# A change to a kernel

A Trainium2 kernel in raw Bass. Each change is traced through the code before it is run; then its result is given, and at the end why.

## The inputs

From the reference program:

~~~python
kernel_name = 'mk_xattn_ffn_d1_seqx_r4_c6ec25'
~~~

The reference program's inputs, by name, type and shape:

~~~text
x: float32 [16, 128, 256]
ctx_1024: float32 [16, 128, 256]
L0_xattn_wqg: float32 [256]
L0_xattn_bqg: float32 [256]
L0_xattn_wkg: float32 [256]
L0_xattn_bkg: float32 [256]
L0_xattn_wvg: float32 [256]
L0_xattn_bvg: float32 [256]
L0_xattn_wql: float32 [256]
L0_xattn_bql: float32 [256]
L0_xattn_wkl: float32 [256]
L0_xattn_bkl: float32 [256]
L0_xattn_wvl: float32 [256]
L0_xattn_bvl: float32 [256]
L0_xattn_wp: float32 [256]
L0_xattn_bp: float32 [256]
L0_ffn_gate_w: float32 [256, 8]
L0_ffn_w1: float32 [8, 256, 1024]
L0_ffn_b1: float32 [8, 1024]
L0_ffn_w2: float32 [8, 1024, 256]
L0_ffn_b2: float32 [8, 256]
~~~

## The kernel

This version passes the check below. Parts that the changes do not touch are left out, as marked.

~~~python
from contextlib import ExitStack
import concourse.bass as bass
from concourse import mybir
ALU = mybir.AluOpType
ACT = mybir.ActivationFunctionType
AX = mybir.AxisListType
F32 = mybir.dt.float32
I32 = mybir.dt.int32
BF16 = mybir.dt.bfloat16
F16 = mybir.dt.float16
P = 128
EPS = 1e-5
BIG = 3.0e38
PARAMS = 20
def after(eng, sem, value):
    if value > 0:
        eng.wait_ge(sem, value)
def xattn_moe_kernel(nc, x, ctx_in, ctx_t, q_rows, ck, vcol, bias9, gate, w1, b1x, w2, out):
    T, _, D = x.shape
    E = w1.shape[0]
    C = D // P
# ... lines 22 to 24 left out
    HD = D // NH
    TOKENS = T * P
    NB = 2 * TOKENS // P + E - 1
    ROWS = TOKENS + P
# ... lines 29 to 31 left out
    NV = 4
    xn_dram = nc.dram_tensor("xn_rows", (ROWS, D + E), F32, kind="Internal").ap()
    with ExitStack() as ctx:
        def sb(name, shape, dt=F32):
            return ctx.enter_context(nc.sbuf_tensor(name, shape, dt))
        def sem(name):
            return ctx.enter_context(nc.semaphore(name))
        PIECE = 1024
        HALF = 2 * PIECE
        SLOT = 4 * PIECE
        SPARE = E
# ... lines 43 to 47 left out
        wsq = sb("wsq", [P, 3 * E])
# ... lines 49 to 58 left out
        XR = sb("XR", [P, 2 * HALF])
        X = XR[:, 0:T * D].rearrange("p (t d) -> p t d", t=T)
        XS = XR[:, :].rearrange("p (n x) -> p n x", n=2)
        XW = [XS[:, n, :].bitcast(F16).rearrange("p (c r f) -> p c r f", c=C, r=2) for n in range(2)]
# ... lines 63 to 75 left out
        xn = early(NV, D)
        xnT = early(C, P)
# ... lines 78 to 87 left out
        qu = att(2, D)
        pr = att(2, 4, HD)
        aT = att(C, P)
        vT = att(NV, NH, P)
        rows = shared[0:1, 2 * 2 * D:2 * 2 * D + 4 * D]
        rout = carver(shared)
        mask = rout(2, T * E)
        mk = [mask[:, n, :].rearrange("p (t e) -> p t e", e=E) for n in range(2)]
        tmpA = rout(T, E)
        tmpB = rout(T, E)
# ... lines 98 to 101 left out
        sel = rout(T)
# ... lines 103 to 107 left out
        XG = rout(3, D + E)
# ... lines 109 to 113 left out
        iotaBX = shared[:, 6400:6400 + NB * T].bitcast(F16).rearrange("p (b t) -> p b t", b=NB)
        scale_row = shared[0:1, 7024:7024 + P]
# ... lines 116 to 119 left out
        ident = sb("ident", [P, P])
# ... lines 121 to 126 left out
        GW = sb("GW", [P, C, E])
        vcols = sb("vcols", [P, 2 * NH + C])
        half = sb("half", [P, 1])
        eps = sb("eps", [P, 1])
        b1sq = sb("b1sq", [P, E, FC])
        st6 = sb("st6", [P, 2, 2, 6])
        mv1 = sb("mv1", [P, T, 2])
        rs1 = sb("rs1", [P, T])
        mv2 = sb("mv2", [P, 2, 2])
        rs2 = sb("rs2", [P, 2, 2])
# ... lines 137 to 139 left out
        iotaE = sb("iotaE", [P, E])
        iota8 = sb("iota8", [P, E])
        iotaB128 = sb("iotaB128", [P, NB])
        iotaR = sb("iotaR", [P, P], F16)
        eyeE = sb("eyeE", [P, E, E])
# ... lines 145 to 147 left out
        m12 = sb("m12", [P, 2, T])
# ... lines 149 to 164 left out
        slot_of = sb("slot_of", [P, NB])
        wslot = sb("wslot", [P, NB], I32)
        tv = sb("tv", [P, NB])
        row_of = sb("row_of", [P, NB], I32)
        picks = sb("picks", [P, 2, E])
        w_of = sb("w_of", [P, NB])
        idle = sb("idle", [P, 1])
        ps = [ctx.enter_context(nc.psum_tensor(f"bank{n}", [P, 512], F32)) for n in range(8)]
        pS = [ps[n][:, 0:4 * HD].rearrange("p (c g e) -> p c g e", c=C, g=2) for n in range(2)]
        ex = [ps[n][:, 4 * HD:8 * HD].rearrange("p (a e) -> p a e", e=HD) for n in range(2)]
        QW = ps[2][:, :].rearrange("p (g d) -> p g d", g=2)
        QB = ps[3][:, :].rearrange("p (g d) -> p g d", g=2)
# ... lines 177 to 187 stand in the diff
        pY = [ps[4][:, 0:D], ps[5][:, 0:D]]
        pGT = ps[6][:, 0:D].rearrange("p (c n) -> p c n", c=C)
        x_in = [sem(f"x_in{n}") for n in range(5)]
        c_in = [sem(f"c_in{n}") for n in range(NV)]
        vt_in = [sem(f"vt_in{n}") for n in range(NV)]
        rows_in, v_in, g_in, b1_in, bias_in = (sem("rows_in"), sem("v_in"), sem("g_in"), sem("b1_in"), sem("bias_in"))
        w_in = [sem(f"w_in{n}") for n in range(4)]
        bias_cut, bias_placed, bias_zero = sem("bias_cut"), sem("bias_placed"), sem("bias_zero")
        w1s_in = [sem(f"w1s_in{n}") for n in range(2)]
        par_in = [sem(f"par_in{n}") for n in range(3)]
        zero_out = sem("zero_out")
        xn_out = [sem(f"xn_out{n}") for n in range(NV)]
        x1_out = sem("x1_out")
        filled, made, eye_step = sem("filled"), sem("made"), sem("eye_step")
        spread, wp_ok = sem("spread"), sem("wp_ok")
        kw_in, kb_in = sem("kw_in"), sem("kb_in")
        b1sq_ok, gram_ok, diag_ok, trace_ok = sem("b1sq_ok"), sem("gram_ok"), sem("diag_ok"), sem("trace_ok")
        gram2_ok, trace2_ok = sem("gram2_ok"), sem("trace2_ok")
        wsum_mm, scale_step, scale1_ok = sem("wsum_mm"), sem("scale_step"), sem("scale1_ok")
        wsum2_mm, scale2_step, scale2_ok = sem("wsum2_mm"), sem("scale2_step"), sem("scale2_ok")
        st1a, st1, rs1a, rs1_ok = sem("st1a"), sem("st1"), sem("rs1a"), sem("rs1_ok")
        st2a, st2, rs2a, rs2b, rs2_ok = sem("st2a"), sem("st2"), sem("rs2a"), sem("rs2b"), sem("rs2_ok")
        qmul, q_ok, kmul, k_ok = sem("qmul"), sem("q_ok"), sem("kmul"), sem("k_ok")
        s_ok, max_ok, exp_ok, inv_ok, pr_ok = sem("s_ok"), sem("max_ok"), sem("exp_ok"), sem("inv_ok"), sem("pr_ok")
        vt_ok, at_ok, as_ok, o_ok, x1_ok = sem("vt_ok"), sem("at_ok"), sem("as_ok"), sem("o_ok"), sem("x1_ok")
        xn_ok, xt_ok, xts_ok, l_ok = sem("xn_ok"), sem("xt_ok"), sem("xts_ok"), sem("l_ok")
        route = sem("route")
        gap_ok, gate_exp, mask_ok, rank_ok = sem("gap_ok"), sem("gate_exp"), sem("mask_ok"), sem("rank_ok")
        v_ok, ohr_ok, table_mm, tok_ok = sem("v_ok"), sem("ohr_ok"), sem("table_mm"), sem("tok_ok")
        perm_ok, wslot_ok, comb_ok, comb_out = sem("perm_ok"), sem("wslot_ok"), sem("comb_ok"), sem("comb_out")
        comb_step, den_ok = sem("comb_step"), sem("den_ok")
        high_ok, low_ok, param_ok, b2_ok = sem("high_ok"), sem("low_ok"), sem("param_ok"), sem("b2_ok")
        gelu_set = sem("gelu_set")
        xg_ok = [sem(f"xg_ok{n}") for n in range(3)]
        pick_ok, got_w, xh_ok = sem("pick_ok"), sem("got_w"), sem("xh_ok")
        gt_ok, gts_ok, h_ok, hb_ok, gelu_ok, hi_ok, lo_ok, y_ok, ys_ok, added = (
            sem("gt_ok"), sem("gts_ok"), sem("h_ok"), sem("hb_ok"), sem("gelu_ok"), sem("hi_ok"), sem("lo_ok"),
            sem("y_ok"), sem("ys_ok"), sem("added"))
        waited_sp, waited_act = sem("waited_sp"), sem("waited_act")
        FIRST, LAST = -2, T + 4
        CONVERTED = 4 * E
        MADE = 10
        FETCH = (0, 1, 2, 4, 5, 6, 8, 9, 10, 12, 13, 14, 15, 16, 17, 18)
        PRODUCT = (3, 4, 5, 7, 8, 9, 11, 12)
        SUMS1 = 14
        def rs1_calls(t):
            return 1 if t == 0 else 2 + t // 4
# ... lines 235 to 247 left out
        def _(sp):
# ... lines 249 to 316 left out
            sp.wait_ge(added, 16 * NB)
        @block.gpsimd
        def _(pool):
            pool.dma_start(vcols[:, :], vcol).then_inc(v_in, 16)
            pool.dma_start(GW[:, :, :].rearrange("p c e -> p (c e)"), gate).then_inc(g_in, 16)
            pool.dma_start(EXPP[:, :, :], b1x).then_inc(b1_in, 16)
            pool.wait_ge(filled, 11)
            pool.affine_select(out=ident[:, :], in_=ident[:, :], compare_op=ALU.not_equal, fill=1.0, base=0,
                               pattern=[[-1, P]], channel_multiplier=1).then_inc(made, 1)
            pool.affine_select(out=notri[:, :], in_=notri[:, :], compare_op=ALU.is_ge, fill=-1.0, base=-1,
                               pattern=[[1, P]], channel_multiplier=-1).then_inc(made, 1)
            pool.iota(iotaE[:, :], pattern=[[1, E]], base=-E, channel_multiplier=0,
                      allow_small_or_imprecise_dtypes=True).then_inc(made, 1)
            pool.iota(iota8[:, :], pattern=[[1, E]], base=0, channel_multiplier=0,
                      allow_small_or_imprecise_dtypes=True).then_inc(made, 1)
            pool.iota(slotno[:, :], pattern=[[0, 1]], base=0, channel_multiplier=1,
                      allow_small_or_imprecise_dtypes=True).then_inc(made, 1)
            pool.iota(tokid[:, :, :], pattern=[[0, 2], [P, T]], base=-TOKENS, channel_multiplier=1,
# ... lines 335 to 341 stand in the diff
                    after(pool, xn_ok, t - 1)
                    pool.tensor_tensor(inv, var, eps[:, :], ALU.add).then_inc(rs2a, 1)
                    pool.wait_ge(rs2a, t + 1)
                    pool.tensor_tensor(inv, inv, half[:, :], ALU.pow).then_inc(rs2b, 1)
                    pool.wait_ge(rs2b, t + 1)
                    pool.tensor_scalar(nmr, mean, inv, -1.0, ALU.mult, ALU.mult).then_inc(rs2_ok, 1)
                t = i + 2
                if 0 <= t < T:
                    pool.wait_ge(c_in[t % NV], 16 * (t // NV + 1))
# ... lines 351 to 353 left out
                    after(pool, s_ok, t - 1)
                    c = CX[:, t % NV, :].rearrange("p (o d) -> p o d", o=1).broadcast_to([P, 2, D])
                    pool.tensor_tensor(k[:, t % 2], c, KW, ALU.mult).then_inc(kmul, 1)
# ... lines 357 to 359 left out
                    pool.tensor_tensor(k[:, t % 2], k[:, t % 2], KB, ALU.add).then_inc(k_ok, 1)
# ... lines 361 to 363 left out
            calls = [0]
            def factors(a, b):
                calls[0] += 1
                inv = rs1[:, a:b]
                pool.wait_ge(st1, b)
                pool.tensor_tensor(inv, mv1[:, a:b, 1:2].rearrange("p t o -> p (t o)"),
# ... lines 370 to 389 stand in the diff
                .then_inc(comb_step, 1)
            pool.wait_ge(comb_step, 1)
            pool.tensor_tensor(tmpB, tmpB, mk[0], ALU.add).then_inc(comb_step, 1)
            pool.wait_ge(comb_step, 2)
            pool.wait_ge(den_ok, 2)
            pool.tensor_tensor(comb, tmpB, den.rearrange("p (t o) -> p t o", o=1).broadcast_to([P, T, E]), ALU.mult)\
                .then_inc(comb_ok, 1)
            pool.wait_ge(tok_ok, 1)
            pool.wait_ge(zero_out, 32)
            pool.wait_ge(comb_out, 16)
            for n in range(NV):
# ... lines 401 to 413 stand in the diff
                    pool.wait_ge(ys_ok, b + 1)
                    pool.indirect_dma_start(out=out,
# ... lines 416 to 421 stand in the diff
            act.dma_start(KW.rearrange("p g d -> p (g d)"), ck[:, 0:2 * D]).then_inc(kw_in, 16)
# ... lines 423 to 429 stand in the diff
                    after(act, o_ok, t)
                    act.activation(aT, pAT, ACT.Copy).then_inc(as_ok, 1)
                t = i
                if 0 <= t < T:
                    n = t % 2
                    act.wait_ge(max_ok, t + 1)
# ... lines 436 to 453 stand in the diff
                    for h in range(NH):
                        act.activation(vT[:, t % NV, h, :], vT[:, t % NV, h, :], ACT.Identity,
# ... lines 456 to 462 stand in the diff
                               scale=scales).then_inc(high_ok, 1)
            def params(src, dst):
# ... lines 465 to 477 stand in the diff
            act.wait_ge(scale1_ok, 3)
            act.wait_ge(perm_ok, 1)
            act.wait_ge(bias_placed, 16 * 3)
            act.wait_ge(bias_zero, 3)
            for n in range(NV):
                act.wait_ge(xn_out[n], 16 * (T // NV))
            held = {"src": bass.ds(act.value_load(perm[0:1, 1:2], min_val=0, max_val=E - 1), 1)}
# ... lines 485 to 503 stand in the diff
                        held["dst"] = held["src"]
                        held["src"] = bass.ds(act.value_load(perm[0:1, g + 2:g + 3], min_val=0, max_val=E - 1), 1)
                    act.wait_ge(low_ok, i)
                    high(u, held["src"], held["dst"], wscale[:, u // 2, held["src"]])
                    if u == 0:
                        params(held["src"], held["dst"])
                    if u == 1:
                        biases(held["src"], held["dst"])
                b = i
                if 0 <= b < NB:
                    n = b % 2
                    after(act, y_ok, b - 1)
# ... lines 516 to 526 left out
                if 0 <= b:
                    act.wait_ge(y_ok, b + 1)
                    after(act, added, 16 * (b - 1))
                    act.wait_ge(got_w, b + 1)
                    act.activation(Y[:, b % 2, :], pY[b % 2], ACT.Copy, scale=w_of[:, b:b + 1]).then_inc(ys_ok, 1)
        @block.vector
        def _(dve):
            def col(a):
                return a.rearrange("p (e o) -> p e o", o=1).broadcast_to([P, E, E])
            def stats(t):
                dve.bn_stats(st6[:, 0, t % 2, :], X[:, t, :]).then_inc(st1a, 1)
            def aggregate(t):
                dve.wait_ge(st1a, t + 1)
                dve.bn_aggr(mv1[:, t, :], st6[:, 0, t % 2, :]).then_inc(st1, 1)
# ... lines 541 to 574 left out
            def power_of(cols, step, first):
# ... lines 576 to 578 left out
                dve.wait_ge(step, first + 1)
                dve.tensor_scalar(bits, bits, -1.0, float(0x5F000000), ALU.mult, ALU.add).then_inc(step, 1)
                dve.wait_ge(step, first + 2)
                dve.tensor_scalar(bits, bits, 0x7F800000, None, ALU.bitwise_and).then_inc(step, 1)
                dve.wait_ge(step, first + 3)
                dve.tensor_scalar(winv[:, cols], bits, -1.0, float(0x7F000000), ALU.mult, ALU.add).then_inc(step, 1)
            up, down = wpow2[:, :].bitcast(F32), winv[:, :].bitcast(F32)
            def scales_of_first():
# ... lines 587 to 589 left out
                dve.scalar_tensor_tensor(out=wsum[:, E:2 * E], in0=wsum[:, 0:E], scalar=float(D), in1=wsum[:, E:2 * E],
                                         op0=ALU.mult, op1=ALU.add).then_inc(scale_step, 1)
                dve.wait_ge(scale_step, 2)
                power_of(slice(0, 2 * E), scale_step, 2)
                dve.tensor_scalar(wscale[:, 0, :], up[:, 0:E], WSCALE, None, ALU.mult).then_inc(scale1_ok, 1)
                dve.tensor_scalar(EXPP[:, :, HSC], up[:, E:2 * E], WSCALE, None, ALU.mult).then_inc(scale1_ok, 1)
                dve.wait_ge(scale_step, 6)
                dve.tensor_scalar(EXPP[:, :, HUN], down[:, 0:E], 1.0 / (WSCALE * XSCALE), None, ALU.mult)\
                   .then_inc(scale1_ok, 1)
            def scales_of_second():
# ... lines 600 to 603 left out
                dve.tensor_scalar(wscale[:, 1, :], up[:, 2 * E:], WSCALE, None, ALU.mult).then_inc(scale2_ok, 1)
                dve.scalar_tensor_tensor(out=y_scale[:, :], in0=up[:, 2 * E:], scalar=WSCALE * WSCALE,
                                         in1=up[:, E:2 * E], op0=ALU.mult, op1=ALU.mult).then_inc(scale2_ok, 1)
                dve.wait_ge(scale2_step, 5)
                dve.scalar_tensor_tensor(out=y_unscale[:, :], in0=down[:, 2 * E:], scalar=1.0 / (WSCALE * WSCALE),
                                         in1=down[:, E:2 * E], op0=ALU.mult, op1=ALU.mult).then_inc(scale2_step, 1)
# ... lines 610 to 621 stand in the diff
                    after(dve, exp_ok, 4 * (t - 1))
# ... lines 623 to 645 stand in the diff
                    traces(PRODUCT.index(i - 1) // 4)
                if i == SUMS1 + 1:
                    scales_of_first()
                if i == 3:
                    dve.wait_ge(b1_in, 16)
                    dve.tensor_tensor(b1sq[:, :, :], EXPP[:, :, 0:FC], EXPP[:, :, 0:FC], ALU.mult).then_inc(b1sq_ok, 1)
                    dve.wait_ge(b1sq_ok, 1)
                    dve.tensor_reduce(wsq[:, E:2 * E], b1sq[:, :, :], AX.X, ALU.add).then_inc(b1sq_ok, 1)
                if 0 <= t < T:
# ... lines 655 to 657 left out
                    dve.wait_ge(wp_ok, 1)
                    after(dve, at_ok, t - 1)
                    dve.wait_ge(zero_out, 32)
                    for c in range(C):
                        dve.scalar_tensor_tensor(out=pr[:, n, 2 * c:2 * c + 2, :], in0=ex[n][:, 2 * c:2 * c + 2, :],
                                                 scalar=vcols[:, 2 * NH + c:2 * NH + c + 1],
# ... lines 664 to 670 stand in the diff
                    dve.wait_ge(x1_ok, t + 1)
                    after(dve, st2, t - 1)
# ... lines 673 to 680 stand in the diff
                steps[0] += 1
                dve.wait_ge(route, steps[0])
# ... lines 683 to 707 stand in the diff
            back = pBack.rearrange("p (e t) -> p e t", t=T)
            chain(dve.tensor_tensor_scan(tmpC.rearrange("p e t -> p (e t)"), segm[:, :, :].rearrange("p e t -> p (e t)"),
                                         pCount, 0.0, ALU.mult, ALU.add))
            last = tmpC[:, :, T - 1:T].rearrange("p e o -> p (e o)")
            chain(dve.tensor_scalar(cnt_i[:, :], last, float(P - 1), None, ALU.add))
            dve.wait_ge(gate_exp, 1)
            dve.tensor_scalar(den, ew, 1.0, None, ALU.add).then_inc(den_ok, 1)
            chain(dve.tensor_scalar(cnt_blk[:, :], cnt_i[:, :], -P, None, ALU.bitwise_and))
            dve.wait_ge(den_ok, 1)
            dve.reciprocal(den, den).then_inc(den_ok, 1)
            chain(dve.tensor_tensor(key[:, :], cnt_blk[:, :], iotaE[:, :], ALU.subtract))
            beside(dve.memset(permf[:, 0:1], float(SPARE)))
            chain(dve.tensor_tensor(gt, row(key[:, :]), col(key[:, :]), ALU.is_gt))
# ... lines 721 to 727 left out
            beside(dve.tensor_reduce(permf[:, 1:E + 1], eqm, AX.X, ALU.add))
            chain(dve.tensor_tensor(tmpA.rearrange("p t e -> p e t"), back, tmpD, ALU.add))
            dve.tensor_copy(perm[:, :], permf[:, :]).then_inc(perm_ok, 1)
            chain(dve.tensor_tensor(picked, mask, tmpA.rearrange("p t e -> p (t e)").rearrange("p (o x) -> p o x", o=1)
                                    .broadcast_to([P, 2, T * E]), ALU.mult))
            with nc.allow_low_precision(reason="whole numbers"):
                chain(dve.tensor_reduce(posi[:, :], picked.rearrange("p n (t e) -> p (n t) e", e=E), AX.X, ALU.add))
            beside(dve.tensor_scalar(blk_i[:, :], posi[:, :], 7, None, ALU.arith_shift_right))
            chain(dve.tensor_scalar(slot_i[:, :], posi[:, :], P - 1, None, ALU.bitwise_and))
            beside(dve.tensor_copy(blk_h[:, :], blk_i[:, :]))
            chain(dve.tensor_copy(slot_f[:, :], slot_i[:, :]))
            N2 = 2 * T
            tokens = tokid[:, :, :].rearrange("p n t -> p (n t)")
# ... lines 741 to 746 stand in the diff
                              ALU.mult).then_inc(v_ok, 1)
            for t in range(N2):
                dve.tensor_scalar(ohR[:, t, :], iotaR[:, :], slot_f[:, t:t + 1], None, ALU.is_equal).then_inc(ohr_ok, 1)
            dve.wait_ge(table_mm, N2)
            chain(dve.tensor_scalar(tv[:, :], pTok, 0.0, slotno[:, 0:1], ALU.is_ge, ALU.mult))
            dve.scalar_tensor_tensor(out=row_of[:, :], in0=pTok, scalar=float(TOKENS), in1=tv[:, :],
                                     op0=ALU.add, op1=ALU.add).then_inc(tok_ok, 1)
            def low(n, src, dst, scales):
                dve.scalar_tensor_tensor(out=whole(piece(dst, n, 1)), in0=whole(piece(src, n)), scalar=scales,
                                         in1=whole(piece(dst, n, 0)), op0=ALU.mult, op1=ALU.subtract).then_inc(low_ok, 1)
            scales_of_second()
            held = {"src": bass.ds(dve.value_load(perm[0:1, 1:2], min_val=0, max_val=E - 1), 1)}
            spare_slot = slice(SPARE, SPARE + 1)
# ... lines 760 to 762 left out
            def slots_of_blocks():
# ... lines 764 to 773 left out
                dve.tensor_scalar(wslot[:, :], slot_of[:, :], float(SPARE), None, ALU.add).then_inc(wslot_ok, 1)
            for i in range(-1, NB + 1):
                b = i + 1
                if b < NB:
                    dve.wait_ge(xh_ok, b + 1)
                    after(dve, h_ok, 2 * (b - 1))
                    dve.scalar_tensor_tensor(out=XT[:, b % 2, 1], in0=pGT, scalar=XSCALE, in1=XT[:, b % 2, 0],
                                             op0=ALU.mult, op1=ALU.subtract).then_inc(gts_ok, 1)
# ... lines 782 to 791 left out
                if 0 <= b < NB:
# ... lines 793 to 795 left out
                    for m in range(2):
# ... lines 797 to 801 left out
                        dve.scalar_tensor_tensor(out=hb[:, part, :], in0=pHT[n][m],
# ... lines 803 to 805 left out
                                                 op0=ALU.mult, op1=ALU.add).then_inc(hb_ok, 1)
                        if m == 0:
                            dve.wait_ge(xg_ok[b % 3], 16 * (b // 3 + 1))
# ... lines 809 to 816 left out
                    dve.tensor_reduce(w_of[:, b:b + 1], picks[:, n, :], AX.X, ALU.add).then_inc(got_w, 1)
                    for m in range(2):
                        part = slice(4 * m, 4 * m + 4)
                        dve.wait_ge(hi_ok, 2 * b + (m + 1))
                        dve.scalar_tensor_tensor(out=hT[:, n, 1, part, :], in0=hf[:, part, :],
                                                 scalar=par[:, HSC:HSC + 1], in1=hT[:, n, 0, part, :],
                                                 op0=ALU.mult, op1=ALU.subtract).then_inc(lo_ok, 1)
        @block.tensor
        def _(pe):
            def squares(to, w):
                pe.wait_ge(w_in[w % 4], 16 * (w // 4 + 1))
                for j in range(2 * PIECE // P):
                    at = (w // E) * HALF + j * P
                    cols = Wtop[:, w % E, at:at + P, 1:2].rearrange("p x o -> p (x o)")
                    mm = pe.matmul(to, cols, cols, start=(j == 0), stop=(j == 2 * PIECE // P - 1))
                return mm
            def keep_busy(to, n):
# ... lines 834 to 851 stand in the diff
                    pe.wait_ge(k_ok, t + 1)
                    after(pe, pr_ok, 2 * (t - 1))
                    for c in range(C):
                        for g in range(2):
                            for h in range(2):
                                ch = slice(c * P + h * HD, c * P + (h + 1) * HD)
# ... lines 858 to 871 stand in the diff
                    after(pe, x1_ok, t)
                    if t == 0:
                        pe.wait_ge(bias_placed, 16 * 3)
                    pe.matmul(pO, ones3[:, :], B2[:, E, :], start=True, stop=False)
                    for h in range(NH):
# ... lines 877 to 922 stand in the diff
                    pe.wait_ge(xg_ok[b % 3], 16 * (b // 3 + 1))
                    after(pe, gts_ok, b)
                    for c in range(C):
                        mm = pe.transpose(pGT[:, c, :], XG[:, b % 3, c * P:(c + 1) * P], ident[:, :])
                    mm.then_inc(gt_ok, 1)
# ... lines 928 to 930 left out
                elif b >= 4:
                    if b == 4:
                        pe.wait_ge(wslot_ok, 1)
                    slot = bass.ds(pe.value_load(wslot[0:1, b:b + 1], min_val=0, max_val=E), 1)
                b = i
                if 0 <= b < NB:
                    n = b % 2
                    if b < 4:
                        pe.wait_ge(low_ok, 2)
                        first = Wh[:, SPARE, 0:4 * PIECE].rearrange("p (c r f) -> p c r f", c=C, r=2)
                    else:
                        pe.wait_ge(w1s_in[n], 16 * ((b - 4) // 2 + 1))
                        first = XW[n]
                    pe.wait_ge(gts_ok, b + 1)
                    after(pe, hb_ok, 2 * (b - 1))
                    for m in range(2):
                        for f in range(4 * m, 4 * m + 4):
                            for c in range(C):
                                for w, v in ((0, 0), (0, 1), (1, 0)):
                                    mm = pe.matmul(pHT[n][m][:, f % 4, :], first[:, c, w, f * P:(f + 1) * P],
                                                   XT[:, n, v, c, :], start=(c == 0 and w == 0 and v == 0),
                                                   stop=(c == C - 1 and w == 1))
                        mm.then_inc(h_ok, 1)
# ... lines 954 to 968 left out
def kernel(**inputs):
# ... lines 970 to 975 left out
    T, N, D = x.shape
# ... lines 977 to 980 left out
    E, _, F = w1.shape
# ... lines 982 to 1010 left out
~~~

## The check

Each version is built for the chip and then run in the instruction-level simulator with its race detector on. The run must end, and the outputs must be finite and agree with the reference within bounds. A version can fail by a data race, a semaphore race, a deadlock, NaN or inf, wrong values, a read of memory that it has not written, or a refusal by the build. The simulator fills memory that was never written with NaN and refuses most reads of bytes that still belong to an earlier tile.

## Change 1, to the kernel above

~~~diff
--- before.py
+++ after.py
@@ -177,11 +177,12 @@
         pAT = ps[4][:, 0:D].rearrange("p (c d) -> p c d", c=C)
         pO = ps[5][:, 0:D]
         pL = ps[6][:, 0:T * E].rearrange("p (t e) -> p t e", e=E)
-        pXT = ps[6][:, 2 * P:2 * P + D].rearrange("p (c n) -> p c n", c=C)
+        pXT = [ps[n][:, 2 * P:2 * P + D].rearrange("p (c n) -> p c n", c=C) for n in (6, 3)]
+        pLast = ps[3][:, 0:2 * E].rearrange("p (t e) -> p t e", e=E)
         pBack = ps[5][:, 0:T * E]
         pCount = ps[5][:, T * E:2 * T * E]
         pGram = ps[7][:, :].rearrange("p (e f) -> p e f", f=P)
-        pGram2 = [ps[n][:, 0:P] for n in range(4)]
+        pGram2 = [ps[n][:, 0:P] for n in range(3)]
         pSum = ps[7][:, 0:3 * E]
         pTok = ps[4][:, 0:NB]
         pHT = [[ps[2 * n + m][:, :].rearrange("p (c n) -> p c n", n=P) for m in range(2)] for n in range(2)]
@@ -335,7 +336,7 @@
                       allow_small_or_imprecise_dtypes=True).then_inc(made, 1)
             def attention(i):
                 t = i - 2
-                if 0 <= t < T:
+                if 0 <= t < T - 2:
                     n = t % 2
                     var, mean, inv, nmr = mv2[:, n, 1:2], mv2[:, n, 0:1], rs2[:, n, 0:1], rs2[:, n, 1:2]
                     pool.wait_ge(st2, t + 1)
@@ -370,20 +371,21 @@
                                    eps[:, :].broadcast_to([P, b - a]), ALU.add).then_inc(rs1a, 1)
                 pool.wait_ge(rs1a, calls[0])
                 pool.tensor_tensor(inv, inv, half[:, :].broadcast_to([P, b - a]), ALU.pow).then_inc(rs1_ok, 1)
-            for i in range(FIRST, LAST):
+            for i in range(FIRST, T):
                 attention(i)
-                if i == T - 2:
-                    pool.iota(iotaB128[:, :], pattern=[[P, NB]], base=0, channel_multiplier=0,
-                              allow_small_or_imprecise_dtypes=True).then_inc(made, 1)
-                    pool.iota(iotaR[:, :], pattern=[[1, P]], base=0, channel_multiplier=0,
-                              allow_small_or_imprecise_dtypes=True).then_inc(made, 1)
-                    pool.iota(eyeE[:, :, :], pattern=[[1, E], [-1, E]], base=0, channel_multiplier=0,
-                              allow_small_or_imprecise_dtypes=True).then_inc(eye_step, 1)
-                    pool.wait_ge(eye_step, 1)
-                    pool.tensor_scalar(eyeE[:, :, :], eyeE[:, :, :], 0.0, None, ALU.is_equal).then_inc(made, 1)
-                if i == T - 1:
-                    pool.iota(iotaBX, pattern=[[1, NB], [0, 2 * T]], base=0, channel_multiplier=0,
-                              allow_small_or_imprecise_dtypes=True).then_inc(made, 1)
+            pool.iota(iotaR[:, :], pattern=[[1, P]], base=0, channel_multiplier=0,
+                      allow_small_or_imprecise_dtypes=True).then_inc(made, 1)
+            pool.iota(iotaB128[:, :], pattern=[[P, NB]], base=0, channel_multiplier=0,
+                      allow_small_or_imprecise_dtypes=True).then_inc(made, 1)
+            pool.iota(eyeE[:, :, :], pattern=[[1, E], [-1, E]], base=0, channel_multiplier=0,
+                      allow_small_or_imprecise_dtypes=True).then_inc(eye_step, 1)
+            pool.wait_ge(eye_step, 1)
+            pool.tensor_scalar(eyeE[:, :, :], eyeE[:, :, :], 0.0, None, ALU.is_equal).then_inc(made, 1)
+            for t in range(T - 2, T):
+                pool.wait_ge(rs2a, t + 1)
+                pool.tensor_tensor(rs2[:, t % 2, 0:1], rs2[:, t % 2, 0:1], half[:, :], ALU.pow).then_inc(rs2b, 1)
+            pool.iota(iotaBX, pattern=[[1, NB], [0, 2 * T]], base=0, channel_multiplier=0,
+                      allow_small_or_imprecise_dtypes=True).then_inc(made, 1)
             pool.wait_ge(mask_ok, 1)
             pool.wait_ge(gate_exp, 1)
             pool.tensor_tensor(tmpB, mk[1], ew.rearrange("p (t o) -> p t o", o=1).broadcast_to([P, T, E]), ALU.mult)\
@@ -401,13 +403,6 @@
                 pool.wait_ge(xn_out[n], 16 * (T // NV))
             pool.wait_ge(x1_out, 16 * T)
             for i in range(-2, NB + 2):
-                b = i + 2
-                if b < NB:
-                    after(pool, gt_ok, b - 2)
-                    after(pool, got_w, b - 2)
-                    pool.indirect_dma_start(out=XG[:, b % 3, :], out_offset=None, in_=xn_dram,
-                                            in_offset=bass.IndirectOffsetOnAxis(ap=row_of[:, b:b + 1], axis=0))\
-                        .then_inc(xg_ok[b % 3], 16)
                 b = i - 2
                 if 0 <= b:
                     after(pool, added, 16 * b)
@@ -416,6 +411,13 @@
                                             out_offset=bass.IndirectOffsetOnAxis(ap=row_of[:, b:b + 1], axis=0),
                                             in_=Y[:, b % 2, :], in_offset=None, compute_op=ALU.add,
                                             bounds_check=ROWS - 1, oob_is_err=True).then_inc(added, 16)
+                b = i + 2
+                if b < NB:
+                    after(pool, gt_ok, b - 2)
+                    after(pool, got_w, b - 2)
+                    pool.indirect_dma_start(out=XG[:, b % 3, :], out_offset=None, in_=xn_dram,
+                                            in_offset=bass.IndirectOffsetOnAxis(ap=row_of[:, b:b + 1], axis=0))\
+                        .then_inc(xg_ok[b % 3], 16)
         @block.scalar
         def _(act):
             act.dma_start(rows, q_rows).then_inc(rows_in, 16)
@@ -423,7 +425,19 @@
             act.dma_start(KB.rearrange("p g d -> p (g d)"), ck[:, 2 * D:4 * D]).then_inc(kb_in, 16)
             act.wait_ge(v_in, 16)
             act.activation(vcols[:, 2 * NH:], vcols[:, 2 * NH:], ACT.Copy, scale=2.0).then_inc(wp_ok, 1)
-            for i in range(FIRST, LAST):
+            def normalised(t):
+                if 0 <= t < T - 2:
+                    act.wait_ge(rs2_ok, t + 1)
+                    after(act, xn_out[t % NV], 16 * (t // NV))
+                    after(act, xt_ok, t - NV + 1)
+                    act.activation(xn[:, t % NV, :], X[:, t, :], ACT.Identity, bias=rs2[:, t % 2, 1:2],
+                                   scale=rs2[:, t % 2, 0:1]).then_inc(xn_ok, 1)
+            def transposed(t):
+                if 0 <= t < T:
+                    act.wait_ge(xt_ok, t + 1)
+                    after(act, l_ok, t)
+                    act.activation(xnT, pXT[t >= T - 2], ACT.Copy).then_inc(xts_ok, 1)
+            for i in range(FIRST, T + 2):
                 t = i - 1
                 if 0 <= t < T:
                     act.wait_ge(at_ok, t + 1)
@@ -436,18 +450,12 @@
                     for a in range(4):
                         act.activation(ex[n][:, a, :], pS[n][:, a // 2, a % 2, :], ACT.Exp, bias=nmax[:, n, a:a + 1],
                                        accum_out=rsum[:, n, a:a + 1]).then_inc(exp_ok, 1)
-                t = i - 2
-                if 0 <= t < T:
-                    act.wait_ge(rs2_ok, t + 1)
-                    after(act, xn_out[t % NV], 16 * (t // NV))
-                    after(act, xt_ok, t - NV + 1)
-                    act.activation(xn[:, t % NV, :], X[:, t, :], ACT.Identity, bias=rs2[:, t % 2, 1:2],
-                                   scale=rs2[:, t % 2, 0:1]).then_inc(xn_ok, 1)
-                t = i - 3
-                if 0 <= t < T:
-                    act.wait_ge(xt_ok, t + 1)
-                    after(act, l_ok, t)
-                    act.activation(xnT, pXT, ACT.Copy).then_inc(xts_ok, 1)
+                if i < T - 1:
+                    normalised(i - 2)
+                    transposed(i - 3)
+                else:
+                    transposed(i - 3)
+                    normalised(i - 2)
                 t = i + 1
                 if 0 <= t < T:
                     act.wait_ge(vt_in[t % NV], 16 * (t // NV + 1))
@@ -456,7 +464,7 @@
                                        bias=vcols[:, NH + h:NH + h + 1], scale=vcols[:, h:h + 1]).then_inc(vt_ok, 1)
             def square_sums(e):
                 act.wait_ge(gram2_ok, e + 1)
-                act.activation(pGram2[e % 4], pGram2[e % 4], ACT.Relu, accum_out=wsq[:, 2 * E + e:2 * E + e + 1])\
+                act.activation(pGram2[e % 3], pGram2[e % 3], ACT.Relu, accum_out=wsq[:, 2 * E + e:2 * E + e + 1])\
                    .then_inc(trace2_ok, 1)
             def high(n, src, dst, scales):
                 act.activation(whole(piece(dst, n, 0)), whole(piece(src, n)), ACT.Copy,
@@ -465,13 +473,15 @@
                 act.activation(slot_par[:, dst, :], EXPP[:, src, :], ACT.Copy).then_inc(param_ok, 1)
             def biases(src, dst):
                 act.activation(B2s[0:3, dst, :], B2[0:3, src, :], ACT.Copy, scale=y_scale[0:3, src]).then_inc(b2_ok, 1)
-            for e in range(2):
+            square_sums(0)
+            transposed(T - 1)
+            for e in range(1, 4):
                 square_sums(e)
             act.wait_ge(gap_ok, 1)
             act.activation(ew, sel, ACT.Exp).then_inc(gate_exp, 1)
             act.wait_ge(gate_exp, 1)
             act.activation(idle[:, :], sel[:, 0:1], ACT.Gelu).then_inc(gelu_set, 1)
-            for e in range(2, 5):
+            for e in range(4, E):
                 square_sums(e)
             act.wait_ge(comb_ok, 1)
             act.dma_start(xn_dram[0:TOKENS, D:D + E].rearrange("(t p) e -> p t e", p=P), comb).then_inc(comb_out, 16)
@@ -485,19 +495,18 @@
             spare_slot = slice(SPARE, SPARE + 1)
             for n in range(2):
                 high(n, held["src"], spare_slot, wscale[:, 0, held["src"]])
-            for e in range(5, E):
-                square_sums(e)
             act.wait_ge(scale2_ok, 3)
             params(held["src"], spare_slot)
             for n in range(2, 4):
                 high(n, held["src"], spare_slot, wscale[:, 1, held["src"]])
-            biases(held["src"], spare_slot)
             for i in range(-1, NB + 1):
                 b = i + 1
                 if b < NB:
                     act.wait_ge(gt_ok, b + 1)
                     after(act, h_ok, 2 * (b - 1))
                     act.activation(XT[:, b % 2, 0], pGT, ACT.Copy, scale=XSCALE).then_inc(xh_ok, 1)
+                if i == 0:
+                    biases(held["src"], spare_slot)
                 if 1 <= i < CONVERTED - 3:
                     u, g = (i - 1) % 4, (i - 1) // 4
                     if u == 0:
@@ -610,12 +619,34 @@
                 dve.wait_ge(scale2_step, 6)
                 dve.tensor_tensor(EXPP[:, :, PICK:PICK + E], eyeE[:, :, :], col(y_unscale[:, :]), ALU.mult)\
                    .then_inc(scale2_ok, 1)
+            def scaled_q(tq):
+                dve.wait_ge(spread, 1)
+                after(dve, q_ok, tq)
+                dve.scalar_tensor_tensor(out=qu, in0=X[:, tq:tq + 1, :].broadcast_to([P, 2, D]),
+                                         scalar=mv1[:, tq, 0:1], in1=QW,
+                                         op0=ALU.subtract, op1=ALU.mult).then_inc(qmul, 1)
+            def affine_q(tq):
+                after(dve, s_ok, tq - 1)
+                dve.wait_ge(qmul, tq + 1)
+                dve.wait_ge(rs1_ok, rs1_calls(tq))
+                dve.wait_ge(spread, 2)
+                dve.scalar_tensor_tensor(out=q[:, tq % 2], in0=qu, scalar=rs1[:, tq:tq + 1],
+                                         in1=QB, op0=ALU.mult, op1=ALU.add).then_inc(q_ok, 1)
+            scaled_q(0)
+            affine_q(0)
             for t in range(1, 4):
                 dve.wait_ge(x_in[1], 16)
                 after(dve, st1, t - 1)
                 stats(t)
                 aggregate(t)
-            for i in range(FIRST, LAST):
+            def normalised(t):
+                dve.wait_ge(rs2b, t + 1)
+                dve.wait_ge(xn_ok, t)
+                dve.wait_ge(xn_out[t % NV], 16 * (t // NV))
+                dve.wait_ge(xt_ok, t - NV + 1)
+                dve.tensor_scalar(xn[:, t % NV, :], X[:, t, :], mv2[:, t % 2, 0:1], rs2[:, t % 2, 0:1],
+                                  ALU.subtract, ALU.mult).then_inc(xn_ok, 1)
+            for i in range(FIRST, T + 1):
                 t, n = i, i % 2
                 if 0 <= t < T:
                     dve.wait_ge(s_ok, t + 1)
@@ -623,23 +654,14 @@
                     dve.tensor_reduce(nmax[:, n, :], pS[n].rearrange("p c g e -> p (c g) e"), AX.X, ALU.max,
                                       negate=True).then_inc(max_ok, 1)
                 tq, ts = i + 2, i + 6
-                if tq < T:
-                    dve.wait_ge(spread, 1)
-                    after(dve, q_ok, tq)
-                    dve.scalar_tensor_tensor(out=qu, in0=X[:, tq:tq + 1, :].broadcast_to([P, 2, D]),
-                                             scalar=mv1[:, tq, 0:1], in1=QW,
-                                             op0=ALU.subtract, op1=ALU.mult).then_inc(qmul, 1)
+                if 0 < tq < T:
+                    scaled_q(tq)
                 if ts < T:
                     dve.wait_ge(x_in[1 + ts // 4], 16)
                     after(dve, st1, ts - 1)
                     stats(ts)
-                if tq < T:
-                    after(dve, s_ok, tq - 1)
-                    dve.wait_ge(qmul, tq + 1)
-                    dve.wait_ge(rs1_ok, rs1_calls(tq))
-                    dve.wait_ge(spread, 2)
-                    dve.scalar_tensor_tensor(out=q[:, tq % 2], in0=qu, scalar=rs1[:, tq:tq + 1],
-                                             in1=QB, op0=ALU.mult, op1=ALU.add).then_inc(q_ok, 1)
+                if 0 < tq < T:
+                    affine_q(tq)
                 if ts < T:
                     aggregate(ts)
                 if i - 1 in PRODUCT and PRODUCT.index(i - 1) % 4 == 3:
@@ -664,7 +686,9 @@
                                                  in1=rinv[:, n, 2 * c:2 * c + 2].rearrange("p (a o) -> p a o", o=1)
                                                  .broadcast_to([P, 2, HD]),
                                                  op0=ALU.mult, op1=ALU.mult).then_inc(pr_ok, 1)
-                t = i - 1
+                t, n = i - 1, (i - 1) % 2
+                if i == T:
+                    normalised(T - 2)
                 if 0 <= t < T:
                     dve.wait_ge(o_ok, t + 1)
                     dve.tensor_tensor(X[:, t, :], pO, X[:, t, :], ALU.add).then_inc(x1_ok, 1)
@@ -673,8 +697,12 @@
                     dve.bn_stats(st6[:, 1, t % 2, :], X[:, t, :]).then_inc(st2a, 1)
                     dve.wait_ge(st2a, t + 1)
                     after(dve, xn_ok, t - 1)
-                    after(dve, rs2_ok, t - 1)
+                    after(dve, rs2_ok, min(t - 1, T - 2))
                     dve.bn_aggr(mv2[:, t % 2, :], st6[:, 1, t % 2, :]).then_inc(st2, 1)
+                    if t >= T - 2:
+                        dve.wait_ge(st2, t + 1)
+                        dve.tensor_tensor(rs2[:, n, 0:1], mv2[:, n, 1:2], eps[:, :], ALU.add).then_inc(rs2a, 1)
+            normalised(T - 1)
             steps = [0]
             def chain(ins):
                 ins.then_inc(route, 1)
@@ -683,25 +711,29 @@
             def beside(ins):
                 ins.then_inc(route, 1)
                 steps[0] += 1
-            def over_e(a):
-                return a.rearrange("p (t o) -> p t o", o=1).broadcast_to([P, T, E])
             def row(a):
                 return a.rearrange("p (o e) -> p o e", o=1).broadcast_to([P, E, E])
-            iota_te = iotaE[:, :].rearrange("p (o e) -> p o e", o=1).broadcast_to([P, T, E])
-            dve.wait_ge(made, MADE)
+            def two_best(logits, a, b):
+                def over(v):
+                    return v.rearrange("p (t o) -> p t o", o=1).broadcast_to([P, b - a, E])
+                number = iotaE[:, :].rearrange("p (o e) -> p o e", o=1).broadcast_to([P, b - a, E])
+                hit, rest = tmpA[:, a:b, :], tmpB[:, a:b, :]
+                for n in range(2):
+                    best, first, mark = m12[:, n, a:b], sel[:, a:b], mk[n][:, a:b, :]
+                    chain(dve.tensor_reduce(best, logits, AX.X, ALU.max))
+                    chain(dve.tensor_tensor(hit, logits, over(best), ALU.is_equal))
+                    chain(dve.tensor_tensor(hit, hit, number, ALU.mult))
+                    chain(dve.tensor_reduce(first, hit, AX.X, ALU.min))
+                    chain(dve.tensor_tensor(mark, number, over(first), ALU.is_equal))
+                    if n == 0:
+                        chain(dve.scalar_tensor_tensor(out=rest, in0=mark, scalar=-BIG, in1=logits,
+                                                       op0=ALU.mult, op1=ALU.add))
+                        logits = rest
+            dve.wait_ge(made, 6)
+            dve.wait_ge(l_ok, T - 2)
+            two_best(pL[:, 0:T - 2, :], 0, T - 2)
             dve.wait_ge(l_ok, T)
-            logits = pL
-            for n in range(2):
-                best = m12[:, n, :]
-                chain(dve.tensor_reduce(best, logits, AX.X, ALU.max))
-                chain(dve.tensor_tensor(tmpA, logits, over_e(best), ALU.is_equal))
-                chain(dve.tensor_tensor(tmpA, tmpA, iota_te, ALU.mult))
-                chain(dve.tensor_reduce(sel, tmpA, AX.X, ALU.min))
-                chain(dve.tensor_tensor(mk[n], iota_te, over_e(sel), ALU.is_equal))
-                if n == 0:
-                    chain(dve.scalar_tensor_tensor(out=tmpB, in0=mk[0], scalar=-BIG, in1=logits,
-                                                   op0=ALU.mult, op1=ALU.add))
-                    logits = tmpB
+            two_best(pLast, T - 2, T)
             dve.tensor_tensor(chosen[:, :].rearrange("p (t e) -> p t e", e=E), mk[0], mk[1], ALU.add).then_inc(mask_ok, 1)
             dve.tensor_tensor(sel, m12[:, 1, :], m12[:, 0, :], ALU.subtract).then_inc(gap_ok, 1)
             dve.wait_ge(rank_ok, 1)
@@ -741,6 +773,7 @@
             dve.wait_ge(x1_out, 16 * T)
             for n in range(NV):
                 dve.wait_ge(xn_out[n], 16 * (T // NV))
+            dve.wait_ge(made, MADE)
             chain(dve.tensor_tensor(ohB, iotaBX, blk_h[:, :].rearrange("p (o t) -> p o t", o=1)
                                     .broadcast_to([P, NB, N2]), ALU.is_equal))
             dve.tensor_tensor(V, ohB, tokens.rearrange("p (o t) -> p o t", o=1).broadcast_to([P, NB, N2]),
@@ -834,18 +867,9 @@
                 for _ in range(n):
                     pe.matmul(to, ones[:, :], ones[:, :], start=True, stop=True)
             def squares_of_second(e):
-                after(pe, trace2_ok, e - 3)
-                squares(pGram2[e % 4], E + e).then_inc(gram2_ok, 1)
-            pe.wait_ge(filled, 2)
-            pe.wait_ge(rows_in, 16)
-            for n in range(2):
-                pe.matmul(ps[2 + n][:, :], scale_row, rows[:, 2 * n * D:(2 * n + 2) * D], start=True, stop=True)\
-                  .then_inc(spread, 1)
-            pe.wait_ge(made, 1)
-            pe.wait_ge(filled, 8)
-            keep_busy(pGram[:, 3, :], 28)
-            for i in range(FIRST, LAST):
-                t = i + 1
+                after(pe, trace2_ok, e - 2)
+                squares(pGram2[e % 3], E + e).then_inc(gram2_ok, 1)
+            def scores(t):
                 if 0 <= t < T:
                     n = t % 2
                     pe.wait_ge(q_ok, t + 1)
@@ -858,14 +882,15 @@
                                 mm = pe.matmul(pS[n][h * HD:(h + 1) * HD, c, g, :], q[:, n, g, ch], k[:, n, g, ch],
                                                start=True, stop=True)
                     mm.then_inc(s_ok, 1)
-                t = i - 3
-                if 0 <= t < T:
-                    pe.wait_ge(xn_ok, t + 1)
-                    after(pe, xts_ok, t)
+            def weights_turned(t):
+                if 0 <= t < T:
+                    pe.wait_ge(pr_ok, 2 * (t + 1))
+                    after(pe, as_ok, t)
                     for c in range(C):
-                        mm = pe.transpose(pXT[:, c, :], xn[:, t % NV, c * P:(c + 1) * P], ident[:, :])
-                    mm.then_inc(xt_ok, 1)
-                t = i - 1
+                        mm = pe.transpose(pAT[:, c, :], pr[:, t % 2, 2 * c:2 * c + 2, :].rearrange("p g e -> p (g e)"),
+                                          ident[:, :])
+                    mm.then_inc(at_ok, 1)
+            def attended(t):
                 if 0 <= t < T:
                     pe.wait_ge(as_ok, t + 1)
                     pe.wait_ge(vt_ok, 4 * (t + 1))
@@ -877,46 +902,84 @@
                         mm = pe.matmul(pO[:, h * HD:(h + 1) * HD], vT[:, t % NV, h, :],
                                        aT[:, h // 2, (h % 2) * HD:(h % 2 + 1) * HD], start=False, stop=(h == NH - 1))
                     mm.then_inc(o_ok, 1)
+            def rows_turned(t):
+                if 0 <= t < T:
+                    pe.wait_ge(xn_ok, t + 1)
+                    after(pe, xts_ok, t)
+                    for c in range(C):
+                        mm = pe.transpose(pXT[t >= T - 2][:, c, :], xn[:, t % NV, c * P:(c + 1) * P], ident[:, :])
+                    mm.then_inc(xt_ok, 1)
+            def logits_of(t):
+                if 0 <= t < T:
+                    pe.wait_ge(xts_ok, t + 1)
+                    if t == 0:
+                        pe.wait_ge(g_in, 16)
+                    to = pL[:, t, :] if t < T - 2 else pLast[:, t - T + 2, :]
+                    for c in range(C):
+                        mm = pe.matmul(to, xnT[:, c, :], GW[:, c, :], start=(c == 0), stop=(c == C - 1))
+                    mm.then_inc(l_ok, 1)
+            pe.wait_ge(filled, 2)
+            pe.wait_ge(rows_in, 16)
+            for n in range(2):
+                pe.matmul(ps[2 + n][:, :], scale_row, rows[:, 2 * n * D:(2 * n + 2) * D], start=True, stop=True)\
+                  .then_inc(spread, 1)
+            pe.wait_ge(made, 1)
+            pe.wait_ge(filled, 8)
+            keep_busy(pGram[:, 3, :], 28)
+            for i in range(FIRST, T - 1):
+                scores(i + 1)
+                rows_turned(i - 3)
+                attended(i - 1)
                 if i in PRODUCT:
                     w = PRODUCT.index(i)
                     after(pe, trace_ok, w // 4)
                     squares(pGram[:, w % 4, :], w).then_inc(gram_ok, 1)
-                if i == SUMS1:
+                elif 0 <= i < SUMS1:
+                    done = sum(1 for p in PRODUCT if p < i)
+                    after(pe, trace_ok, done // 4)
+                    keep_busy(pGram[:, 3, :], 12)
+                elif i == SUMS1:
                     pe.wait_ge(trace_ok, 2)
                     pe.wait_ge(b1sq_ok, 2)
                     pe.matmul(pSum[:, 0:2 * E], ones32[:, :], wsq[:, 0:2 * E], start=True, stop=True).then_inc(wsum_mm, 1)
-                t = i - 3
-                if 0 <= t < T:
-                    pe.wait_ge(xts_ok, t + 1)
-                    if t == 0:
-                        pe.wait_ge(g_in, 16)
-                    for c in range(C):
-                        mm = pe.matmul(pL[:, t, :], xnT[:, c, :], GW[:, c, :], start=(c == 0), stop=(c == C - 1))
-                    mm.then_inc(l_ok, 1)
-                t = i
-                if 0 <= t < T:
-                    pe.wait_ge(pr_ok, 2 * (t + 1))
-                    after(pe, as_ok, t)
-                    for c in range(C):
-                        mm = pe.transpose(pAT[:, c, :], pr[:, t % 2, 2 * c:2 * c + 2, :].rearrange("p g e -> p (g e)"),
-                                          ident[:, :])
-                    mm.then_inc(at_ok, 1)
-            for e in range(2):
+                    keep_busy(pGram2[2], 10)
+                logits_of(i - 3)
+                weights_turned(i)
+            rows_turned(T - 4)
+            attended(T - 2)
+            weights_turned(T - 1)
+            keep_busy(pGram2[2], 6)
+            logits_of(T - 4)
+            rows_turned(T - 3)
+            attended(T - 1)
+            squares_of_second(0)
+            logits_of(T - 3)
+            rows_turned(T - 2)
+            keep_busy(pGram2[2], 6)
+            logits_of(T - 2)
+            squares_of_second(1)
+            rows_turned(T - 1)
+            keep_busy(pGram2[2], 6)
+            logits_of(T - 1)
+            for e in range(2, 4):
                 squares_of_second(e)
-            pe.wait_ge(made, MADE)
+            pe.wait_ge(made, 6)
             pe.wait_ge(mask_ok, 1)
             by_expert = chosen[:, :].rearrange("p (t e) -> p e t", e=E)
             pe.matmul(pBack, notri[:, :], by_expert, start=True, stop=True)
             pe.matmul(pCount, ones[:, :], by_expert, start=True, stop=True).then_inc(rank_ok, 1)
-            for e in range(2, E):
+            for e in range(4, E):
                 squares_of_second(e)
             pe.wait_ge(trace2_ok, E)
             pe.matmul(pSum[:, 2 * E:], ones32[:, :], wsq[:, 2 * E:], start=True, stop=True).then_inc(wsum2_mm, 1)
+            keep_busy(pGram2[0], 16)
             pe.wait_ge(v_ok, 1)
             for t in range(2 * T):
                 pe.wait_ge(ohr_ok, t + 1)
                 pe.matmul(pTok, ohR[:, t, :], V[:, :, t], start=(t == 0), stop=(t == 2 * T - 1)).then_inc(table_mm, 1)
-            keep_busy(pGram2[0], 32)
+                if t < 2 * T - 1:
+                    keep_busy(pGram2[0], 1)
+            keep_busy(pGram2[0], 40)
             for i in range(-1, NB + 1):
                 b = i + 1
                 if b < NB:
~~~

### Trace

1. The diff in order.
- PSUM: `pXT` becomes a pair in banks 6 and 3, `pLast` is added in bank 3, and `pGram2` shrinks to banks 0 to 2.
- Pool: its rs2 work stops at tile T-3. The late iotas move after the loop, and two `pow` steps on `rs2a`/`rs2b` are added for tiles T-2 and T-1. In the block loop the scatter now precedes the gather.
- Scalar: `normalised` stops at T-3, `transposed` picks a bank, the `square_sums` are re-split, and `biases` moves to i == 0.
- Vector: q of tile 0 comes earlier. The last two tiles get their add (`rs2a`) and their `xn` (`xn_ok`) here. The top-two search is split at T-2, and the `made` waits are split into 6 and MADE.
- Tensor: the loop becomes functions with a written-out tail, and `keep_busy` calls are added.

2. Bank 3. `QB` fills `ps[3]` and `QW` fills `ps[2]`. Can `pXT[1]` overwrite QB too early? Its first write is `rows_turned(T-2)`, which waits for `xn_ok` T-1. That increment is the vector engine's `normalised(T-2)` at i == T, after `affine_q(T-1)` at i = T-3. `scores(T-1)` waits `q_ok` T, so QB and QW have no reader left by then. The bank-2 `keep_busy` in the SUMS1 branch comes at i = 14, and the FETCH and PRODUCT numbers suggest T = 16, so 14 is T-2, after `scores(T-1)`. Nothing collides.

3. `pLast` beside `pXT[1]`. `logits_of(T-2)` waits `xts_ok` T-1, so the scalar read of bank 3 is over. `rows_turned(T-1)` clears written-bits in bank 3, but the group for T-2 has already stopped and its data stay. `two_best(pL…)` reads bank 6 after `l_ok` T-2. From then on the tail writes banks 3, 2, 1 and 0, so that overlap is clean.

4. `pGram2` with three banks. For e the wait is `trace2_ok` e-2, so the sum of e-3 is complete: e=3 needs 1 and e=7 needs 5. `squares_of_second(0)` writes bank 0 after `attended(T-1)`, whose `as_ok` T implies that every `pr` read of `ex` is done. On the scalar side the order is `transposed(T-2)`, `square_sums(0)`, `transposed(T-1)`. The tensor queue runs squares 0, rows T-2, squares 1, rows T-1, so no cycle forms.

5. `keep_busy(pGram[:, 3, :], 12)` in bank 7. At i=6 done=3, so there is no wait, and slice 3 has not yet been filled by w=3 at i=7. At i=10 done=6 and `trace_ok` 1 is waited. At i=13 done=8 and `trace_ok` 2 is waited. Slices 0 to 2 keep their data when bits are cleared, because each product has stopped. DVE `traces(1)` at i=13 needs `gram_ok` 8 from i=12 and `s_ok` 14, also from i=12, so the tensor wait is met.

6. The tail's waits. `rows_turned(T-4)` needs `xn_ok` T-3 (scalar, i=T-2). `logits_of(T-4)` needs `xts_ok` T-3 (scalar, i=T-1, now before `normalised(T-3)`). `attended(T-1)` needs `as_ok` T (scalar, i=T). `normalised(T-2)` on vector needs `rs2b` T-1, which the pool gives after `rs2a` T-1, which the vector engine gave at i=T-1. No ring of waits appears.

7. `rs2a` now has two incrementing engines. The pool does, for t up to T-3:
`pool.tensor_tensor(inv, var, eps[:, :], ALU.add).then_inc(rs2a, 1)` and `pool.wait_ge(rs2a, t + 1)`.
The vector engine does, for t = T-2 and T-1:
`dve.tensor_tensor(rs2[:, n, 0:1], mv2[:, n, 1:2], eps[:, :], ALU.add).then_inc(rs2a, 1)`.
With T=16, the pool at t=13 waits `rs2a` >= 14. Its own adds for tiles 0 to 12 give 13, and its add for tile 13 gives 14. Can the vector add for tile 14 supply the fourteenth increment instead?

8. Vector waits before that add (i=15, t=14) are: `o_ok` 15, `x1_ok` 15, `st2` 14, `st2a` 15, then `after(dve, xn_ok, t - 1)` = 13, `after(dve, rs2_ok, min(t - 1, T - 2))` = 13, and finally `st2` 15. `rs2_ok` 13 shows that the pool finished tiles 0 to 12. `xn_ok` 13 shows that the scalar engine normalised tiles 0 to 12. Neither says anything of tile 13. The `min` changes nothing: t-1 never exceeds T-2.

9. Does another path order it? The pool runs tile 13 at its i=15. Its last k product (t=i+2=15) is at i=13, so `k_ok` and `s_ok` are met without tile 13. `o_ok` 15 comes from `attended(14)`, after `rows_turned(12)`, which needs `xn_ok` 13 and `xts_ok` 12, neither of which needs tile 13. `as_ok` 15 and the exps of tile 15 come at scalar i=15, before `normalised(13)` there. `at_ok` 14 also depends on nothing later. Lines 655 to 657 are left out, but they stand in the softmax of tile 15 and the printed lines show no pool increment there that would cover tile 13.

10. So once `st2` 14 is out, the pool's add of tile 13 and the vector's add of tile 14 have no order. The pool's wait for 14 can be met by the vector increment while the pool's own add is in flight, and the `pow` would then read `inv` unordered. For t=15 the vector waits `rs2_ok` 14, so the second increment is ordered; the first alone is loose.

11. Slot reuse. Tile 14's add writes `rs2[:,0,0:1]`, last read by scalar tile 12, covered by `xn_ok` 13. Tile 15 writes slot 1 after `xn_ok` 14. The `xn_ok` increments of the two engines are chained by `dve.wait_ge(xn_ok, t)`.

12. The `made` count. Six come before the loop; afterwards iotaR 7, iotaB128 8, eyeE 9, iotaBX 10. The vector engine waits 6 for `iotaE` and MADE before `iotaBX`. The tensor engine waits 6 for `notri`. That holds on the printed lines.

13. Overlays. `two_best` now writes `mask`, `tmpA` and `tmpB` in `shared` while `xn` and `xnT` of the last two tiles are live. The carver `early` is in lines left out, so this stays undecided. `o_ok` T covers `aT` and `vT`.

14. The block loop. The pool at i scatters i-2 and then gathers i+2. `ys_ok` i-1 needs gathers that were issued earlier, and `added` still guards. `biases` at i == 0 precedes the change of `held["src"]` at i=1. Both hold.

15. Weighing: the unordered increment of `rs2a` at tile T-2 is the only fault found on the printed lines. In usual timing the pool is an iteration ahead and the values come out right, but a race detector goes by order, not timing. The forecast is a semaphore race on `rs2a`, with the undecided overlay of `mask` against `xnT` second.

Verdict before the run: it fails with a semaphore race (chance of passing: 23 in 100).

### Result

The version failed with a semaphore race.

~~~text
SemaphoreRace: DVE (I-4200) increments semaphore 161:rs2a from 14 to 15 and is not ordered after Pool (I-1431)'s wait for it >= 14, which can be met by Pool (I-1429) (incremented it to 14) and also by this update: on hardware the wait may pass after either.
~~~

## Trying a fix

Step 10 found it: the DVE's tile T-2 add is `rs2a` 14 to 15, and I-1431 is Pool's tile T-3 wait for 14, met by I-1429. The add must follow `rs2_ok` T-2, which comes after that wait; waiting beside it delays no `bn_aggr`.

~~~diff
--- before.py
+++ after.py
@@ -701,4 +701,5 @@
                     dve.bn_aggr(mv2[:, t % 2, :], st6[:, 1, t % 2, :]).then_inc(st2, 1)
                     if t >= T - 2:
+                        dve.wait_ge(rs2_ok, T - 2)
                         dve.wait_ge(st2, t + 1)
                         dve.tensor_tensor(rs2[:, n, 0:1], mv2[:, n, 1:2], eps[:, :], ALU.add).then_inc(rs2a, 1)
~~~

Pool's last `rs2_ok` increment follows all its own `rs2a` waits up to T-2, so both vector adds are now ordered after them. Pool reaches that count from `st2` T-2 and `xn_ok` T-4, both given without tile T-2's add, so no ring of waits forms. `xn_ok`, the other semaphore with two incrementing engines, is already chained. The remaining risk is a fault hidden so far, chiefly the undecided overlay of `mask` in `shared`. Chance of passing: 80 in 100.

The patched version passed the check.

The pass bears out the forecast: no fault behind the first shows in the check, and the overlay named as the main risk raises nothing there; the patched version was not run on a chip. The patch cures the fault and keeps the whole change. It gives up the overlap of the vector add of tile T-2 with Pool's `pow` and `tensor_scalar` of tile T-3. A wait there for `rs2b` T-2 would also order it.

## Why change 1 failed

The rule comes from how a wait for at least a count works: an increment that it did not count is safe when it is ordered after the wait, or after the increments that the wait counted.

In the passing kernel the same `rs2a` waits stood, but Pool alone incremented the semaphore, so each later increment came after the wait in Pool's own program order.

Harm on a chip is unclear. An early pass lets `pow` follow Pool's `ADD` unwaited, yet both use the same partitions on the same Q7 cores, while the Trainium skill's GPSIMD page warns of a read of partitions that a different core wrote.

The trace in hindsight. Steps 7 to 10 decided it. One number in step 8 is false: `after(dve, st2, t - 1)` at t = 14 asks for `st2` 13, not 14; the conclusion does not rest on it. Step 2's T = 16 was inferred from printed lists, and the message's numbers agree with it. Step 9 rested partly on left-out lines of the softmax; the message confirms that no order was found. Step 13 left the overlay of `mask`, `tmpA` and `tmpB` with `xn` and `xnT` open; the patched version passes with those lines unchanged, which settles it for the check. Step 15's remark that Pool runs an iteration ahead is a guess.

To carry over. When a second engine starts incrementing a counting semaphore that another engine already waits on, check each of its increments against every wait that it could satisfy but that does not count it: it must be ordered after that wait, or after the increments which that wait counts; a wait on a count one tile short leaves one open.
